# A change to a kernel

A Trainium2 kernel in Tile for eight cores. Each change is traced through the code before it is run; then its result is given, and at the end why.

## The inputs

From the reference program:

~~~python
kernel_name = 'mk_macaron_d1_jaxref_r2_50e679'
~~~

The reference program's inputs, by name, type and shape, before any split over the cores:

~~~text
L0_attn_x: bfloat16 [4, 4096, 512]
L0_attn_qkv_w: bfloat16 [1536, 512]
L0_attn_qkv_b: bfloat16 [1536]
L0_attn_rpb: bfloat16 [16, 25]
L0_attn_proj_w: bfloat16 [512, 512]
L0_attn_proj_b: bfloat16 [512]
L0_ffn_weight: bfloat16 [512, 512]
L0_ffn_bias: bfloat16 [512]
~~~

## The kernel

This version passes the check below.

~~~python
import concourse.bass as bass
from concourse import mybir
from concourse.libnrt import PhysicalAddress, get_dma_mask_from_physical, logical_to_physical_core_id
from concourse.masks import make_identity
A = mybir.AluOpType
F32 = mybir.dt.float32
BF = mybir.dt.bfloat16
I16 = mybir.dt.int16
ET = mybir.EngineType
ACT = mybir.ActivationFunctionType
AX = mybir.AxisListType.X
NTOK = 16384
OWN = 2048
HALO = 6
LOC = OWN + 2 * HALO
QH = 52
QP = 2 * QH
NB = 10
NBC = 6
KPAD = 2092
QPAD = NB * 2 * QP
SCALE = 32 ** -0.5
EPS = 1e-5
def input_shard_spec():
    return {}
def kernel(tc, ins, outs):
    nc = tc.nc
    xin = ins["L0_attn_x"].rearrange("b l d -> (b l) d")
    wqkv, bqkv = ins["L0_attn_qkv_w"], ins["L0_attn_qkv_b"]
    rpb, wp, bp = ins["L0_attn_rpb"], ins["L0_attn_proj_w"], ins["L0_attn_proj_b"]
    wf, bf = ins["L0_ffn_weight"], ins["L0_ffn_bias"]
    out = outs[0].rearrange("b l d -> (b l) d")
    pid = nc.partition_id()
    import contextlib
    with contextlib.ExitStack() as es:
        ec = es.enter_context
        const = ec(tc.sbuf_pool(name="const", bufs=1))
        big = ec(tc.sbuf_pool(name="big", bufs=1))
        wk = ec(tc.sbuf_pool(name="wk", bufs=2))
        wa = ec(tc.sbuf_pool(name="wa", bufs=3))
        sm = ec(tc.sbuf_pool(name="sm", bufs=6))
        cp = ec(tc.sbuf_pool(name="cp", bufs=2))
        xld = ec(tc.sbuf_pool(name="xld", bufs=4))
        pmm = ec(tc.psum_pool(name="pmm", bufs=2))
        ptr = ec(tc.psum_pool(name="ptr", bufs=2))
        psS = ec(tc.psum_pool(name="psS", bufs=2))
        pso = ec(tc.psum_pool(name="pso", bufs=2))
        def perm_view(ap):
            return ap.rearrange("p (b j) -> p j b", b=16)
        def jb(ap):
            return ap.rearrange("p (j b) -> p j b", b=16)
        ec(tc.manual_schedule(engines={ET.Pool}))
        gath = nc.dram_tensor("gath", [8, 8, 128, 1024], BF)
        wfn = cp.tile([128, 4, 512], BF, name="wn")
        for rt in range(4):
            nc.sync.dma_start(out=wfn[:, rt, :], in_=wf[:, :].rearrange("(b j) i -> j b i", j=32)[8 * rt:8 * rt + 8])
        xcur = {}
        def load_x(g):
            t = xld.tile([128, 2, 512], BF, name="xs")
            nc.sync.dma_start(out=t[:], in_=xin[bass.ds(pid * OWN + 256 * g, 256), :].rearrange("(p t) d -> p t d", t=2))
            xcur[g] = t
        load_x(0)
        xh = big.tile([12, 512], BF, name="xh")
        nc.sync.dma_start(out=xh[0:6, :], in_=xin[bass.ds((pid + 7) % 8 * OWN + (OWN - 6), 6), :])
        nc.sync.dma_start(out=xh[6:12, :], in_=xin[bass.ds((pid + 1) % 8 * OWN, 6), :])
        load_x(1)
        load_x(2)
        wqn = {}
        def load_wq(c):
            t = cp.tile([128, 4, 512], BF, name="wn")
            nc.scalar.dma_start(out=t[:], in_=wqkv[512 * c:512 * c + 512, :].rearrange("(t p) d -> p t d", p=128))
            wqn[c] = t
        load_wq(0)
        bq = const.tile([128, 12], BF, name="bq")
        nc.scalar.dma_start(out=bq[:], in_=bqkv[:].rearrange("(t p) -> p t", p=128))
        rp = const.tile([16, 25], BF, name="rp")
        nc.scalar.dma_start(out=rp[:], in_=rpb[:, :])
        brow = const.tile([128, 2, 512], BF, name="brow")
        nc.scalar.dma_start(out=brow[:, 0, :], in_=bf[:].unsqueeze(0).broadcast_to([128, 512]))
        nc.scalar.dma_start(out=brow[:, 1, :], in_=bp[:].unsqueeze(0).broadcast_to([128, 512]))
        ident = const.tile([128, 128], BF, name="ident")
        make_identity(nc, ident[:])
        mhalf = const.tile([128, 1], F32, name="mhalf")
        nc.vector.memset(mhalf[:], -0.5)
        bqf = const.tile([128, 12], F32, name="bqf")
        nc.vector.tensor_copy(bqf[:], bq[:])
        hb = const.tile([128, 512], BF, name="hb")
        xnT = big.tile([128, 4, KPAD], BF, name="xnT")
        QT = big.tile([128, 4, QPAD], BF, name="QT")
        KT = big.tile([128, 4, KPAD], BF, name="KT")
        aT = QT
        x1 = big.tile([128, 16, 512], BF, name="x1")
        x1h = big.tile([128, 512], BF, name="x1h")
        nc.gpsimd.memset(xnT[:, :, LOC:KPAD], 0.0)
        nc.gpsimd.memset(QT[:, :, OWN:QPAD], 0.0)
        nc.gpsimd.memset(KT[:, :, LOC:KPAD], 0.0)
        NV = 3
        vbuf = []
        for i in range(NV):
            vb = big.tile([128, 16, 33], BF, name=f"vb{i}")
            nc.gpsimd.memset(vb[:, :, 32:33], 1.0)
            vbuf.append(vb)
        NE = 6
        ebuf = []
        en = [0]
        for i in range(NE):
            eb = big.tile([128, 428], BF, name=f"eb{i}")
            nc.gpsimd.memset(eb[:, 416:428], 1.0)
            ebuf.append(eb)
        tmid = big.tile([128, 4, 4, QH], BF, name="tmid")
        tfull = big.tile([128, 4, 4, 6], BF, name="tfull")
        tfirst = big.tile([128, 4, 4, QH], BF, name="tfirst")
        tlast = big.tile([128, 4, 4, QH], BF, name="tlast")
        def tables():
            N = 128
            scr = [nc.dram_tensor(f"scr{k}", [16, 64, N], BF) for k in range(2)]
            er = const.tile([16, 2, N], BF, name="er")
            nc.vector.memset(er[:], 0.0)
            exr = const.tile([16, 25], BF, name="exr")
            nc.scalar.activation(exr[:], rp[:], ACT.Exp)
            rev = const.tile([16, 25], BF, name="rev")
            for idx in range(25):
                nc.vector.tensor_copy(rev[:, 24 - idx:25 - idx], exr[:, idx:idx + 1])
            nc.vector.tensor_copy(er[:, 0, 0:1], rev[:, 18:19])
            nc.vector.tensor_copy(er[:, 0, N - 12:N], rev[:, 6:18])
            nc.vector.tensor_copy(er[:, 1, 0:7], rev[:, 18:25])
            nc.vector.tensor_copy(er[:, 1, N - 18:N], rev[:, 0:18])
            for k in range(2):
                nc.scalar.dma_start(out=scr[k][:, :, :], in_=er[:, k, :].unsqueeze(1).broadcast_to([16, 64, N]))
            def toep(s, i0, n, j):
                flat = s[:, :, :].rearrange("h a n -> h (a n)")
                v = flat[:, 0:64 * (N - 1)].rearrange("h (p m) -> p h m", m=N - 1)
                return v[:, :, i0:i0 + n].rearrange("p (r j) m -> p r j m", j=4)[:, :, j, :]
            for j in range(4):
                for half in range(2):
                    nc.sync.dma_start(out=tmid[64 * half:64 * half + 64, j, :, :], in_=toep(scr[0], 0, QH, j))
                    nc.sync.dma_start(out=tfull[64 * half:64 * half + 64, j, :, :], in_=toep(scr[1], 14 * half, 6, j))
            pm = const.tile([128, 1], F32, name="pm")
            nc.gpsimd.memset(pm[:], 1.0)
            def keep(p0, lo, hi):
                nc.gpsimd.affine_select(out=pm[p0:p0 + 64, :], in_=pm[p0:p0 + 64, :], pattern=[[0, 1]], compare_op=A.is_ge,
                                        fill=0.0, base=-lo, channel_multiplier=1)
                nc.gpsimd.affine_select(out=pm[p0:p0 + 64, :], in_=pm[p0:p0 + 64, :], pattern=[[0, 1]], compare_op=A.is_ge,
                                        fill=0.0, base=hi, channel_multiplier=-1)
            keep(0, 6, 18)
            keep(64, 13, 25)
            return pm
        def tables2(pm):
            var = big.tile([128, 2, 16, 6], BF, name="var")
            nc.vector.tensor_scalar(var[:, 0, :, :], tfull[:].rearrange("p j r i -> p (j r) i"), pm[:, 0:1], None, A.mult)
            for half, i0 in ((0, 0), (1, 14)):
                nc.vector.tensor_copy(var[64 * half:64 * half + 64, 1, :, :],
                                      tmid[64 * half:64 * half + 64].rearrange("p j r i -> p (j r) i")[:, :, i0:i0 + 6])
            sel = big.tile([128, 16, 6], BF, name="sel")
            nc.sync.dma_start(out=sel[0:64, :, :], in_=var[0:64, bass.ds(pid % 2, 1), :, :].rearrange("p o c i -> p (o c) i"))
            nc.sync.dma_start(out=sel[64:128, :, :], in_=var[64:128, bass.ds((pid + 1) % 2, 1), :, :].rearrange("p o c i -> p (o c) i"))
            nc.vector.tensor_copy(tfirst[:], tmid[:])
            nc.vector.tensor_copy(tlast[:], tmid[:])
            nc.vector.tensor_copy(tfirst[0:64].rearrange("p j r i -> p (j r) i")[:, :, 0:6], sel[0:64, :, :])
            nc.vector.tensor_copy(tlast[64:128].rearrange("p j r i -> p (j r) i")[:, :, 14:20], sel[64:128, :, :])
        def quant(st, y, P, G, rstd=None, post=1.0, veng=None):
            veng = veng or nc.gpsimd
            ab = (wk if st else wa).tile([128, 2, 512], BF, name=f"ab{st}")
            yv = y[0:P, 0:G, :]
            amt = sm.tile([128, 2, 16], F32, name="am")
            am = amt[0:P, 0:G, :]
            nc.vector.tensor_reduce(am, yv.rearrange("p g (j b) -> p g b j", b=16), AX, A.max, apply_absolute_value=True)
            yield
            a = sm.tile([128, 2, 16], F32, name="a")
            av = a[0:P, 0:G, :]
            nc.vector.tensor_scalar(av, am, 1.0 / 7.5, 1e-30, A.mult, A.max)
            rf = sm.tile([128, 2, 16], F32, name="rf")
            nc.vector.reciprocal(rf[0:P, 0:G, :], av)
            d = sm.tile([128, 2, 16], BF, name="d")
            nc.vector.tensor_copy(d[0:P, 0:G, :], rf[0:P, 0:G, :])
            sb = sm.tile([128, 2, 16], BF, name="sb")
            sbv = sb[0:P, 0:G, :]
            yield
            v = wa.tile([128, 2, 512], BF, name=f"v{st}")
            for g in range(G):
                veng.tensor_tensor(jb(v[0:P, g, :]), jb(y[0:P, g, :]),
                                        d[0:P, g, :].unsqueeze(1).broadcast_to([P, 32, 16]), A.mult)
            yield
            if rstd is not None:
                s = sm.tile([128, 2, 16], F32, name="s")
                nc.gpsimd.tensor_tensor(s[0:P, 0:G, :], am, rstd[0:P, 0:G].unsqueeze(2).broadcast_to([P, G, 16]), A.mult)
                nc.gpsimd.tensor_scalar(sbv, s[0:P, 0:G, :], 1e-30, None, A.max)
            else:
                nc.gpsimd.tensor_scalar(sbv, av, post, None, A.mult)
            vv = v[0:P, 0:G, :]
            Mv = ab[0:P, 0:G, :]
            nc.vector.tensor_scalar(Mv.bitcast(I16), vv.bitcast(I16), 0x7f80, 0x40, A.bitwise_and, A.bitwise_or)
            nc.vector.tensor_scalar(Mv, Mv, 1.5, 16.0, A.max, A.mult)
            yield
            nc.vector.tensor_tensor(vv, vv, Mv, A.add)
            nc.vector.tensor_tensor(vv, vv, Mv, A.subtract)
            yield
            xd = v
            for g in range(G):
                nc.vector.tensor_tensor(jb(xd[0:P, g, :]), jb(v[0:P, g, :]),
                                        sb[0:P, g, :].unsqueeze(1).broadcast_to([P, 32, 16]), A.mult)
            yield
            return xd
        def run(*gens):
            live = [g for g in gens if g is not None]
            while live:
                for g in list(live):
                    try:
                        next(g)
                    except StopIteration:
                        live.remove(g)
        wfT = const.tile([128, 4, 512], BF, name="wfT")
        wqT = const.tile([128, 4, 1536], BF, name="wqT")
        wpT = const.tile([128, 4, 512], BF, name="wpT")
        def prep_wf(g):
            y = wk.tile([128, 2, 512], BF, name="y1")
            for u in range(2):
                nc.scalar.copy(jb(y[:, u, :]), perm_view(wfn[:, 2 * g + u, :]))
            yield
            wd = yield from quant(1, y, 128, 2, None, post=0.5, veng=nc.vector)
            for u in range(2):
                ps = ptr.tile([128, 4, 128], BF, name="tr")
                for k in range(4):
                    nc.tensor.transpose(ps[:, k, :], wd[:, u, 128 * k:128 * k + 128], ident[:])
                nc.scalar.copy(wfT[:, :, 128 * (2 * g + u):128 * (2 * g + u) + 128], ps[:])
                yield
        def prep_wq(c):
            if c:
                load_wq(c)
            for rt in range(4 * c, 4 * c + 4):
                src = wk.tile([128, 512], BF, name="wpm")
                nc.scalar.copy(jb(src[:]), perm_view(wqn[c][:, rt % 4, :]))
                ps = ptr.tile([128, 4, 128], BF, name="tr")
                for k in range(4):
                    nc.tensor.transpose(ps[:, k, :], src[:, 128 * k:128 * k + 128], ident[:])
                nc.scalar.copy(wqT[:, :, 128 * rt:128 * rt + 128], ps[:])
                yield
        bpe = const.tile([128, 512], BF, name="bpe")
        def prep_wp():
            wpn = cp.tile([128, 4, 512], BF, name="wn")
            for rt in range(4):
                nc.scalar.dma_start(out=wpn[:, rt, :], in_=wp[:, :].rearrange("(b j) i -> j b i", j=32)[8 * rt:8 * rt + 8])
            for rt in range(4):
                ps = ptr.tile([128, 4, 128], BF, name="tr")
                for k in range(4):
                    nc.tensor.transpose(ps[:, k, :], wpn[:, rt, 128 * k:128 * k + 128], ident[:])
                nc.scalar.copy(wpT[:, :, 128 * rt:128 * rt + 128], ps[:])
                yield
            bvb = wk.tile([128, 4, 128], BF, name="bvb")
            nc.gpsimd.tensor_copy(bvb[:], bq[:, 8:12].unsqueeze(2).broadcast_to([128, 4, 128]))
            ps = pmm.tile([128, 512], F32, name="mm")
            for k in range(4):
                nc.tensor.matmul(ps[:], lhsT=bvb[:, k, :], rhs=wpT[:, k, :], start=(k == 0), stop=(k == 3))
            nc.vector.tensor_tensor(jb(bpe[:]), jb(ps[:]), perm_view(brow[:, 1, :]), A.add)
            yield
        def rstd_from(vals, P, G, scale, eps):
            with tc.high_priority(offset=400):
                ve = sm.tile([128, 2], F32, name="ve")
                nc.gpsimd.tensor_scalar(ve[0:P, 0:G], vals, scale, eps, A.mult, A.add)
                rs = sm.tile([128, 2], F32, name="rs")
                nc.gpsimd.tensor_tensor(rs[0:P, 0:G], ve[0:P, 0:G], mhalf[0:P, 0:1].broadcast_to([P, G]), A.pow)
            return rs
        Q2 = 7.5 * 7.5
        def ffn_mm(st, xd, P, G):
            ps = ptr.tile([128, 4, 2, 128], BF, name="tr")
            for g in range(G):
                for k in range(4):
                    nc.tensor.transpose(ps[:, k, g, 0:P], xd[0:P, g, 128 * k:128 * k + 128], ident[0:P, 0:P])
            xT = wk.tile([128, 4, 2, 128], BF, name=f"xT{st}")
            with tc.high_priority(offset=300):
                nc.scalar.copy(xT[:, :, 0:G, 0:P], ps[:, :, 0:G, 0:P])
            yield
            for g in range(G):
                po = pmm.tile([128, 512], F32, name="mm")
                for k in range(4):
                    nc.tensor.matmul(po[0:P, :], lhsT=xT[:, k, g, 0:P], rhs=wfT[:, k, :], start=(k == 0), stop=(k == 3))
                yield g, po
        res = {}
        def A1(g, veng=None):
            halo = g < 0
            P, G = (12, 1) if halo else (128, 2)
            def src(u):
                return xh[:, :] if halo else xcur[g][:, u, :]
            mv = sm.tile([128, 2, 2], F32, name="mv")
            y = wa.tile([128, 2, 512], BF, name="y0")
            nm = sm.tile([128, 2], F32, name="nm")
            for u in range(G):
                st = sm.tile([128, 6], F32, name="st")
                nc.vector.bn_stats(st[0:P, :], src(u))
                nc.vector.bn_aggr(mv[0:P, u, :], st[0:P, :])
            nc.vector.tensor_scalar(nm[0:P, 0:G], mv[0:P, 0:G, 0], -1.0, None, A.mult)
            yield
            for u in range(G):
                nc.scalar.activation(jb(y[0:P, u, :]), perm_view(src(u)), ACT.Identity, bias=nm[0:P, u:u + 1])
            rs = rstd_from(mv[0:P, 0:G, 1], P, G, Q2, Q2 * EPS)
            yield
            xd = yield from quant(0, y, P, G, rs, veng=veng)
            res["A", g] = (xd, src)
        def A2(g):
            halo = g < 0
            P, G = (12, 1) if halo else (128, 2)
            xd, src = res.pop(("A", g))
            xb = wa.tile([128, 2, 512], BF, name="xb")
            for u in range(G):
                with tc.high_priority(offset=-300):
                    nc.gpsimd.tensor_tensor(jb(xb[0:P, u, :]), perm_view(src(u)), jb(hb[0:P, :]), A.add)
            sums = sm.tile([128, 2], F32, name="sums")
            ssq = sm.tile([128, 2], F32, name="ssq")
            nm2 = sm.tile([128, 2], F32, name="nm2")
            dsts = [x1h[0:P, :]] if halo else [x1[:, 2 * g + u, :] for u in range(G)]
            for it in ffn_mm(0, xd, P, G):
                if it is None:
                    yield
                    continue
                u, po = it
                with tc.high_priority(offset=300):
                    nc.vector.scalar_tensor_tensor(dsts[u], po[0:P, :], 1.0, xb[0:P, u, :], A.mult, A.add, accum_out=sums[0:P, u:u + 1])
                yield
            nc.vector.tensor_scalar(nm2[0:P, 0:G], sums[0:P, 0:G], -1.0 / 512, None, A.mult)
            for u in range(G):
                jk = wk.tile([128, 512], BF, name="jk")
                nc.scalar.activation(jk[0:P, :], dsts[u], ACT.Square, bias=nm2[0:P, u:u + 1], accum_out=ssq[0:P, u:u + 1])
            yield
            rs2 = rstd_from(ssq[0:P, 0:G], P, G, 1.0 / 512, EPS)
            yield
            xn = wk.tile([128, 2, 512], BF, name="xn")
            for u in range(G):
                with tc.high_priority(offset=300):
                    nc.vector.tensor_scalar(xn[0:P, u, :], dsts[u], nm2[0:P, u:u + 1], rs2[0:P, u:u + 1], A.add, A.mult)
            yield
            res["X", g] = (xn, dsts)
        def A3(g):
            halo = g < 0
            P, G = (12, 1) if halo else (128, 2)
            xn, dsts = res.pop(("X", g))
            ps = ptr.tile([128, 4, 2, 128], BF, name="tr")
            for u in range(G):
                for k in range(4):
                    nc.tensor.transpose(ps[:, k, u, 0:P], xn[0:P, u, 128 * k:128 * k + 128], ident[0:P, 0:P])
            if halo:
                nc.scalar.copy(xnT[:, :, 0:6], ps[:, :, 0, 0:6])
                nc.scalar.copy(xnT[:, :, OWN + 6:OWN + 12], ps[:, :, 0, 6:12])
            else:
                c = 6 + 256 * g
                with tc.high_priority(offset=300):
                    nc.scalar.copy(xnT[:, :, c:c + 256].rearrange("q k (p u) -> q k p u", u=2), ps[:].rearrange("q k u p -> q k p u"))
                for u in range(G):
                    with tc.high_priority(offset=-300):
                        nc.gpsimd.tensor_tensor(dsts[u], dsts[u], bpe[:], A.add)
            yield
        def B(g):
            c0, n = 6 + 256 * g, 256
            for r2 in range(2):
                ps = pmm.tile([128, 2, 256], F32, name="mm")
                for rr in range(2):
                    r = 2 * r2 + rr
                    for k in range(4):
                        nc.tensor.matmul(ps[:, rr, :], lhsT=wqT[:, k, 128 * r:128 * r + 128], rhs=xnT[:, k, c0:c0 + n],
                                         start=(k == 0), stop=(k == 3))
                for rr in range(2):
                    r = 2 * r2 + rr
                    with tc.high_priority(offset=300):
                        nc.scalar.activation(QT[:, r, c0 - 6:c0 - 6 + n], ps[:, rr, :], ACT.Identity, bias=bqf[:, r:r + 1])
                yield
                ps = pmm.tile([128, 2, 256], F32, name="mm")
                for rr in range(2):
                    r = 4 + 2 * r2 + rr
                    for k in range(4):
                        nc.tensor.matmul(ps[:, rr, :], lhsT=wqT[:, k, 128 * r:128 * r + 128], rhs=xnT[:, k, c0:c0 + n],
                                         start=(k == 0), stop=(k == 3))
                with tc.high_priority(offset=300):
                    nc.scalar.copy(KT[:, 2 * r2:2 * r2 + 2, c0:c0 + n], ps[:])
                yield
        def Bhalo():
            ps = pmm.tile([128, 4, 2, 6], F32, name="mm")
            for r in range(4):
                for e, c0 in enumerate((0, OWN + 6)):
                    for k in range(4):
                        nc.tensor.matmul(ps[:, r, e, :], lhsT=wqT[:, k, 512 + 128 * r:512 + 128 * r + 128],
                                         rhs=xnT[:, k, c0:c0 + 6], start=(k == 0), stop=(k == 3))
            for e, c0 in enumerate((0, OWN + 6)):
                nc.scalar.copy(KT[:, :, c0:c0 + 6], ps[:, :, e, :])
            yield
        def C(b):
            Es = []
            vbs = []
            for pr in range(2):
                q0 = QP * (2 * b + pr)
                vb = vbuf[(2 * b + pr) % NV]
                ps = pmm.tile([128, 512], F32, name="mm")
                for k in range(4):
                    for half in range(2):
                        s0 = q0 + QH * half
                        nc.tensor.matmul(ps[64 * half:64 * half + 64, :], lhsT=xnT[:, k, s0:s0 + 64],
                                         rhs=wqT[:, k, 1024:1536], start=(k == 0), stop=(k == 3))
                with tc.high_priority(offset=300):
                    nc.scalar.copy(vb[:, :, 0:32], ps[:].rearrange("p (h d) -> p h d", h=16))
                vbs.append(vb)
                yield
            for jp in range(2):
                sp = [psS.tile([128, 2, 4, QH], F32, name="S") for _ in range(2)]
                for pr in range(2):
                    for r in range(4):
                        for half in range(2):
                            s0 = QP * (2 * b + pr) + QH * half
                            for jj in range(2):
                                j = 2 * jp + jj
                                nc.tensor.matmul(sp[jj][64 * half:64 * half + 64, pr, r, :],
                                                 lhsT=KT[32 * j:32 * j + 32, r, s0:s0 + 64],
                                                 rhs=QT[32 * j:32 * j + 32, r, s0:s0 + QH], start=True, stop=True)
                yield
                for jj in range(2):
                    j = 2 * jp + jj
                    Ef = ebuf[en[0] % NE]
                    en[0] += 1
                    E = Ef[:, 0:416].rearrange("p (a r q) -> p a r q", a=2, r=4)
                    with tc.high_priority(offset=300):
                        nc.scalar.activation(E, sp[jj][:], ACT.Exp, scale=SCALE)
                    if b in (0, NB - 1):
                        for pr in range(2):
                            tab = tfirst if (b == 0 and pr == 0) else (tlast if (b == NB - 1 and pr == 1) else tmid)
                            nc.vector.tensor_tensor(E[:, pr], E[:, pr], tab[:, j], A.mult)
                    else:
                        with tc.high_priority(offset=300):
                            nc.vector.tensor_tensor(E, E, tmid[:, j].unsqueeze(1).broadcast_to([128, 2, 4, QH]), A.mult)
                    Es.append(Ef)
                    yield
            for pr in range(2):
                q0 = QP * (2 * b + pr)
                at = wk.tile([128, 16, 32], BF, name="at")
                for hf in range(2):
                    po = pso.tile([128, 8, 33], F32, name="po")
                    for hh in range(8):
                        h = 8 * hf + hh
                        j, r = h % 4, h // 4
                        for half in range(2):
                            e0 = QH * (4 * pr + r)
                            nc.tensor.matmul(po[64 * half:64 * half + 64, hh, :], lhsT=Es[j][64 * half:64 * half + 64, e0:e0 + 64],
                                             rhs=vbs[pr][64 * half:64 * half + 64, h, :], start=True, stop=True)
                    rc = sm.tile([128, 8], F32, name="rc")
                    with tc.high_priority(offset=300):
                        nc.vector.reciprocal(rc[:], po[:, :, 32])
                    with tc.high_priority(offset=300):
                        nc.vector.tensor_tensor(at[:, 8 * hf:8 * hf + 8, :], po[:, :, 0:32],
                                                rc[:].unsqueeze(2).broadcast_to([128, 8, 32]), A.mult)
                    yield
                ps2 = ptr.tile([128, 4, 128], BF, name="tr")
                for k in range(4):
                    nc.tensor.transpose(ps2[:, k, :], at[:, 4 * k:4 * k + 4, :].rearrange("p h d -> p (h d)"), ident[:])
                for half in range(2):
                    with tc.high_priority(offset=300):
                        nc.scalar.copy(aT[:, :, q0 + QH * half:q0 + QH * half + QH], ps2[:, :, 64 * half:64 * half + QH])
                yield
        def D1(t2, veng=None):
            G = 2
            sums = sm.tile([128, 2], F32, name="sums")
            ssq = sm.tile([128, 2], F32, name="ssq")
            nm2 = sm.tile([128, 2], F32, name="nm2")
            x2 = wa.tile([128, 2, 512], BF, name="x2")
            y = wk.tile([128, 2, 512], BF, name="y1")
            for g in range(G):
                t = 2 * t2 + g
                ps = pmm.tile([128, 512], F32, name="mm")
                for k in range(4):
                    nc.tensor.matmul(ps[:], lhsT=aT[:, k, 256 * t2 + g:256 * t2 + 256:2], rhs=wpT[:, k, :], start=(k == 0), stop=(k == 3))
                with tc.high_priority(offset=300):
                    nc.vector.scalar_tensor_tensor(x2[:, g, :], ps[:], 1.0, x1[:, t, :], A.mult, A.add, accum_out=sums[:, g:g + 1])
                yield
            nc.vector.tensor_scalar(nm2[:, 0:G], sums[:, 0:G], -1.0 / 512, None, A.mult)
            for g in range(G):
                nc.vector.tensor_scalar(y[:, g, :], x2[:, g, :], nm2[:, g:g + 1], None, A.add)
                jk = wk.tile([128, 512], BF, name="jk")
                nc.scalar.activation(jk[:], x2[:, g, :], ACT.Square, bias=nm2[:, g:g + 1], accum_out=ssq[:, g:g + 1])
            yield
            rs = rstd_from(ssq[:, 0:G], 128, G, Q2 / 512, Q2 * EPS)
            xd = yield from quant(1, y, 128, G, rs, veng=veng)
            for g in range(G):
                with tc.high_priority(offset=-300):
                    nc.gpsimd.tensor_tensor(x2[:, g, :], x2[:, g, :], hb[:], A.add)
            res["D", t2] = (xd, x2)
        def D2(t2):
            xd, x2 = res.pop(("D", t2))
            mine = cp.tile([128, 2, 512], BF, name="mine")
            for it in ffn_mm(1, xd, 128, 2):
                if it is None:
                    yield
                    continue
                g, po = it
                with tc.high_priority(offset=300):
                    nc.vector.tensor_tensor(mine[:, g, :].rearrange("p (b j) -> p j b", b=16), jb(po[:]), jb(x2[:, g, :]), A.add)
                yield
            to_rank0(t2, mine)
            yield
        last = {}
        def to_rank0(c, mine):
            if c < NBC:
                inc = cc.remote_dma_broadcast_einops(gath[c], mine[:].rearrange("p t d -> p (t d)"), remote_sem=cc.sems[c],
                                                     repeat="R p f -> S R p f")
                cc.wait_inc(cc.sems[c], inc, acquire=[gath[:, :, :, :]])
                rows = out[:, :].rearrange("(r c p t) d -> r c p (t d)", r=8, c=8, t=2)
                nc.sync.dma_start(out=rows[:, c], in_=gath[c])
                return
            last[c] = mine
            if c < 7:
                return
            for arm in tc.SwitchCoreId([ET.Pool, ET.SP]):
                rank, base = arm.logical % 8, arm.logical - arm.logical % 8
                pas = [PhysicalAddress.from_phys(logical_to_physical_core_id(base + r, arm.node_id_4), node_id=arm.node_id_4)
                       for r in range(8)]
                masks = [get_dma_mask_from_physical(p.phys, pas[0].phys) for p in pas]
                for c, mine in last.items():
                    if rank:
                        cc.remote_dma(gath[c, rank], mine[:].rearrange("p t d -> p (t d)"), remote_sem=cc.sems[c],
                                      pid=pas[0].pnc, routing_id=pas[0].rid, dma_engine_mask=masks[rank])
                    else:
                        rows = out[:, :].rearrange("(r c p t) d -> r c p (t d)", r=8, c=8, t=2)
                        nc.sync.dma_start(out=rows[0, c], in_=mine[:].rearrange("p t d -> p (t d)"))
                        cc.wait_inc(cc.sems[c], sum(m.bit_count() for m in masks[1:]), acquire=[gath[:, :, :, :]])
                        nc.sync.dma_start(out=rows[1:8, c], in_=gath[c, 1:8])
        def chain(*gens):
            for g in gens:
                yield from g
        run(prep_wf(0), prep_wf(1), A1(0, nc.vector), prep_wq(0))
        nc.gpsimd.tensor_scalar(jb(hb[:]), perm_view(brow[:, 0, :]), 0.5, None, A.mult)
        run(A1(1, nc.vector), prep_wq(1), prep_wq(2))
        pm = tables()
        run(A2(0), A1(-1), prep_wp())
        run(A1(2), chain(A2(-1), A3(-1)))
        bwin = {0: [0], 1: [1], 2: [2], 3: [3], 4: [4, 5], 5: [6], 6: [7], 7: [8, 9]}
        cc = ec(tc.collective(replica_groups=[list(range(8))], shared_outs=[gath[:, :, :, :]], sems=8))
        for s in range(2, 13):
            if s + 1 < 8:
                load_x(s + 1)
            gens = []
            if s < 10:
                gens.append(chain(A3(s - 2), B(s - 2)))
            if s == 12:
                gens += [D2(6), D2(7)]
            elif s >= 6:
                gens.append(D2(s - 6))
            if s == 11:
                gens += [D1(6, nc.vector), D1(7)]
            elif 5 <= s < 11:
                gens.append(D1(s - 5))
            if 3 <= s < 11:
                gens.append(chain(*[C(b) for b in bwin[s - 3]]))
            if s == 3:
                tables2(pm)
                run(Bhalo())
            if s < 9:
                gens.append(A2(s - 1))
            if s < 7:
                gens.append(A1(s + 1))
            run(*gens)
~~~

## The check

Each version is built for the chip and then run in the instruction-level simulator with its race detector on. The run must end, and the outputs must be finite and agree with the reference within bounds. A version can fail by a data race, a semaphore race, a deadlock, NaN or inf, wrong values, a read of memory that it has not written, or a refusal by the build. The simulator fills memory that was never written with NaN and refuses most reads of bytes that still belong to an earlier tile. Tile gives a tile its slot at its first write; tiles of one tag take their slots in the order in which the code first writes them, while other ready work may be reordered; a deadlock over slots is found when the kernel is built.

## Change 1, to the kernel above

~~~diff
--- before.py
+++ after.py
@@ -16,7 +16,6 @@
 QH = 52
 QP = 2 * QH
 NB = 10
-NBC = 6
 KPAD = 2092
 QPAD = NB * 2 * QP
 SCALE = 32 ** -0.5
@@ -38,9 +37,10 @@
         big = ec(tc.sbuf_pool(name="big", bufs=1))
         wk = ec(tc.sbuf_pool(name="wk", bufs=2))
         wa = ec(tc.sbuf_pool(name="wa", bufs=3))
+        w4 = ec(tc.sbuf_pool(name="w4", bufs=4))
         sm = ec(tc.sbuf_pool(name="sm", bufs=6))
         cp = ec(tc.sbuf_pool(name="cp", bufs=2))
-        xld = ec(tc.sbuf_pool(name="xld", bufs=4))
+        xld = ec(tc.sbuf_pool(name="xld", bufs=5))
         pmm = ec(tc.psum_pool(name="pmm", bufs=2))
         ptr = ec(tc.psum_pool(name="ptr", bufs=2))
         psS = ec(tc.psum_pool(name="psS", bufs=2))
@@ -160,7 +160,6 @@
             nc.vector.tensor_copy(tlast[64:128].rearrange("p j r i -> p (j r) i")[:, :, 14:20], sel[64:128, :, :])
         def quant(st, y, P, G, rstd=None, post=1.0, veng=None):
             veng = veng or nc.gpsimd
-            ab = (wk if st else wa).tile([128, 2, 512], BF, name=f"ab{st}")
             yv = y[0:P, 0:G, :]
             amt = sm.tile([128, 2, 16], F32, name="am")
             am = amt[0:P, 0:G, :]
@@ -176,7 +175,7 @@
             sb = sm.tile([128, 2, 16], BF, name="sb")
             sbv = sb[0:P, 0:G, :]
             yield
-            v = wa.tile([128, 2, 512], BF, name=f"v{st}")
+            v = (w4 if st else wa).tile([128, 2, 512], BF, name=f"v{st}")
             for g in range(G):
                 veng.tensor_tensor(jb(v[0:P, g, :]), jb(y[0:P, g, :]),
                                         d[0:P, g, :].unsqueeze(1).broadcast_to([P, 32, 16]), A.mult)
@@ -187,7 +186,10 @@
                 nc.gpsimd.tensor_scalar(sbv, s[0:P, 0:G, :], 1e-30, None, A.max)
             else:
                 nc.gpsimd.tensor_scalar(sbv, av, post, None, A.mult)
+            return v, sb
+        def quant2(v, sb, P, G):
             vv = v[0:P, 0:G, :]
+            ab = wk.tile([128, 2, 512], BF, name="M")
             Mv = ab[0:P, 0:G, :]
             nc.vector.tensor_scalar(Mv.bitcast(I16), vv.bitcast(I16), 0x7f80, 0x40, A.bitwise_and, A.bitwise_or)
             nc.vector.tensor_scalar(Mv, Mv, 1.5, 16.0, A.max, A.mult)
@@ -217,7 +219,8 @@
             for u in range(2):
                 nc.scalar.copy(jb(y[:, u, :]), perm_view(wfn[:, 2 * g + u, :]))
             yield
-            wd = yield from quant(1, y, 128, 2, None, post=0.5, veng=nc.vector)
+            v, sb = yield from quant(1, y, 128, 2, None, post=0.5, veng=nc.vector)
+            wd = yield from quant2(v, sb, 128, 2)
             for u in range(2):
                 ps = ptr.tile([128, 4, 128], BF, name="tr")
                 for k in range(4):
@@ -282,7 +285,7 @@
             def src(u):
                 return xh[:, :] if halo else xcur[g][:, u, :]
             mv = sm.tile([128, 2, 2], F32, name="mv")
-            y = wa.tile([128, 2, 512], BF, name="y0")
+            y = wk.tile([128, 2, 512], BF, name="y0")
             nm = sm.tile([128, 2], F32, name="nm")
             for u in range(G):
                 st = sm.tile([128, 6], F32, name="st")
@@ -294,13 +297,18 @@
                 nc.scalar.activation(jb(y[0:P, u, :]), perm_view(src(u)), ACT.Identity, bias=nm[0:P, u:u + 1])
             rs = rstd_from(mv[0:P, 0:G, 1], P, G, Q2, Q2 * EPS)
             yield
-            xd = yield from quant(0, y, P, G, rs, veng=veng)
+            v, sb = yield from quant(0, y, P, G, rs, veng=veng)
+            res["A1", g] = (v, sb, src)
+        def A1b(g):
+            P, G = (12, 1) if g < 0 else (128, 2)
+            v, sb, src = res.pop(("A1", g))
+            xd = yield from quant2(v, sb, P, G)
             res["A", g] = (xd, src)
         def A2(g):
             halo = g < 0
             P, G = (12, 1) if halo else (128, 2)
             xd, src = res.pop(("A", g))
-            xb = wa.tile([128, 2, 512], BF, name="xb")
+            xb = wk.tile([128, 2, 512], BF, name="xb")
             for u in range(G):
                 with tc.high_priority(offset=-300):
                     nc.gpsimd.tensor_tensor(jb(xb[0:P, u, :]), perm_view(src(u)), jb(hb[0:P, :]), A.add)
@@ -456,7 +464,7 @@
             sums = sm.tile([128, 2], F32, name="sums")
             ssq = sm.tile([128, 2], F32, name="ssq")
             nm2 = sm.tile([128, 2], F32, name="nm2")
-            x2 = wa.tile([128, 2, 512], BF, name="x2")
+            x2 = w4.tile([128, 2, 512], BF, name="x2")
             y = wk.tile([128, 2, 512], BF, name="y1")
             for g in range(G):
                 t = 2 * t2 + g
@@ -473,10 +481,14 @@
                 nc.scalar.activation(jk[:], x2[:, g, :], ACT.Square, bias=nm2[:, g:g + 1], accum_out=ssq[:, g:g + 1])
             yield
             rs = rstd_from(ssq[:, 0:G], 128, G, Q2 / 512, Q2 * EPS)
-            xd = yield from quant(1, y, 128, G, rs, veng=veng)
+            v, sb = yield from quant(1, y, 128, G, rs, veng=veng)
             for g in range(G):
                 with tc.high_priority(offset=-300):
                     nc.gpsimd.tensor_tensor(x2[:, g, :], x2[:, g, :], hb[:], A.add)
+            res["D1", t2] = (v, sb, x2)
+        def D1b(t2):
+            v, sb, x2 = res.pop(("D1", t2))
+            xd = yield from quant2(v, sb, 128, 2)
             res["D", t2] = (xd, x2)
         def D2(t2):
             xd, x2 = res.pop(("D", t2))
@@ -489,66 +501,61 @@
                 with tc.high_priority(offset=300):
                     nc.vector.tensor_tensor(mine[:, g, :].rearrange("p (b j) -> p j b", b=16), jb(po[:]), jb(x2[:, g, :]), A.add)
                 yield
-            to_rank0(t2, mine)
-            yield
-        last = {}
-        def to_rank0(c, mine):
-            if c < NBC:
-                inc = cc.remote_dma_broadcast_einops(gath[c], mine[:].rearrange("p t d -> p (t d)"), remote_sem=cc.sems[c],
-                                                     repeat="R p f -> S R p f")
-                cc.wait_inc(cc.sems[c], inc, acquire=[gath[:, :, :, :]])
-                rows = out[:, :].rearrange("(r c p t) d -> r c p (t d)", r=8, c=8, t=2)
-                nc.sync.dma_start(out=rows[:, c], in_=gath[c])
-                return
-            last[c] = mine
-            if c < 7:
-                return
+            pending[t2] = mine
+            yield
+        pending = {}
+        def send():
+            rows = out[:, :].rearrange("(r c p t) d -> r c p (t d)", r=8, c=8, t=2)
             for arm in tc.SwitchCoreId([ET.Pool, ET.SP]):
                 rank, base = arm.logical % 8, arm.logical - arm.logical % 8
                 pas = [PhysicalAddress.from_phys(logical_to_physical_core_id(base + r, arm.node_id_4), node_id=arm.node_id_4)
                        for r in range(8)]
                 masks = [get_dma_mask_from_physical(p.phys, pas[0].phys) for p in pas]
-                for c, mine in last.items():
+                for c, mine in pending.items():
                     if rank:
                         cc.remote_dma(gath[c, rank], mine[:].rearrange("p t d -> p (t d)"), remote_sem=cc.sems[c],
                                       pid=pas[0].pnc, routing_id=pas[0].rid, dma_engine_mask=masks[rank])
                     else:
-                        rows = out[:, :].rearrange("(r c p t) d -> r c p (t d)", r=8, c=8, t=2)
+                        if c == 0:
+                            cc.wait_entry_barrier(synchronizes=[gath[:, :, :, :]])
                         nc.sync.dma_start(out=rows[0, c], in_=mine[:].rearrange("p t d -> p (t d)"))
                         cc.wait_inc(cc.sems[c], sum(m.bit_count() for m in masks[1:]), acquire=[gath[:, :, :, :]])
                         nc.sync.dma_start(out=rows[1:8, c], in_=gath[c, 1:8])
+            pending.clear()
         def chain(*gens):
             for g in gens:
                 yield from g
-        run(prep_wf(0), prep_wf(1), A1(0, nc.vector), prep_wq(0))
+        run(prep_wf(0), prep_wf(1), chain(A1(0, nc.vector), A1b(0)), prep_wq(0))
         nc.gpsimd.tensor_scalar(jb(hb[:]), perm_view(brow[:, 0, :]), 0.5, None, A.mult)
-        run(A1(1, nc.vector), prep_wq(1), prep_wq(2))
+        run(chain(A1(1, nc.vector), A1b(1)), prep_wq(1), prep_wq(2))
         pm = tables()
         run(A2(0), A1(-1), prep_wp())
-        run(A1(2), chain(A2(-1), A3(-1)))
-        bwin = {0: [0], 1: [1], 2: [2], 3: [3], 4: [4, 5], 5: [6], 6: [7], 7: [8, 9]}
+        run(A1(2), chain(A1b(-1), A2(-1), A3(-1)))
         cc = ec(tc.collective(replica_groups=[list(range(8))], shared_outs=[gath[:, :, :, :]], sems=8))
-        for s in range(2, 13):
-            if s + 1 < 8:
-                load_x(s + 1)
-            gens = []
-            if s < 10:
-                gens.append(chain(A3(s - 2), B(s - 2)))
-            if s == 12:
-                gens += [D2(6), D2(7)]
-            elif s >= 6:
-                gens.append(D2(s - 6))
-            if s == 11:
-                gens += [D1(6, nc.vector), D1(7)]
-            elif 5 <= s < 11:
-                gens.append(D1(s - 5))
-            if 3 <= s < 11:
-                gens.append(chain(*[C(b) for b in bwin[s - 3]]))
-            if s == 3:
+        bat = {2: [0], 3: [1], 4: [2], 5: [3], 6: [4, 5], 7: [6], 8: [7], 9: [8, 9]}
+        for s in range(1, 13):
+            if s + 2 < 8:
+                load_x(s + 2)
+            if s == 2:
                 tables2(pm)
                 run(Bhalo())
-            if s < 9:
-                gens.append(A2(s - 1))
-            if s < 7:
-                gens.append(A1(s + 1))
+            gens = []
+            if 1 <= s <= 8:
+                gens.append(chain(A3(s - 1), B(s - 1)))
+            gens += [D2(t) for t in {6: [0], 7: [1], 8: [2], 9: [3], 10: [4], 11: [5, 6], 12: [7]}.get(s, [])]
+            if s in bat:
+                gens.append(chain(*[C(b) for b in bat[s]]))
+            if s <= 7:
+                gens.append(A2(s))
+            gens += [D1b(t) for t in {5: [0], 6: [1], 7: [2], 8: [3], 9: [4], 10: [5], 11: [7]}.get(s, [])]
+            if s + 1 <= 7:
+                gens.append(A1b(s + 1))
+            if 4 <= s <= 9:
+                gens.append(D1(s - 4))
+            if s == 10:
+                gens += [chain(D1(6, nc.vector), D1b(6)), D1(7)]
+            if s + 2 <= 7:
+                gens.append(A1(s + 2))
             run(*gens)
+            if pending:
+                send()
~~~

### Trace

1. Diff, in order.
 - `NBC` goes.
 - New pool `w4` (bufs=4). `xld` goes from 4 to 5 slots.
 - `quant` loses `ab`. Its `v1` tile moves to `w4`, and it now returns `v, sb`.
 - New `quant2` holds the rounding and uses tag `M` in `wk` (2 slots).
 - `prep_wf` calls both halves.
 - `y0` and `xb` move from `wa` (3) to `wk` (2).
 - `A1` is split into `A1`/`A1b` and `D1` into `D1`/`D1b`, joined through `res`. `x2` moves to `w4`.
 - `D2` stores `pending[t2] = mine`. `send()` replaces `to_rank0`: every chunk goes by `cc.remote_dma` to rank 0 inside `SwitchCoreId`, with `wait_entry_barrier` on rank 0 at c == 0.
 - The main loop starts at s=1 with new step maps.

2. Names. `NBC`, `bwin`, `last` and `to_rank0` have no remaining use. `quant2` takes `v, sb, P, G` and defines `vv` and `Mv` itself. `cc` is bound before the first `send()` at s=6. `pending` is bound at definition time, and `pending.clear()` stands after the arm loop, so every arm sees the same chunks.

3. Space, in bytes per partition; a [128,2,512] BF tile is 2048.
 - Removed: `ab0` 3 slots, `ab1` 2, one slot each of `y0` and `xb`: −7.
 - Added: `v1` +1, `x2` +1, `M` +2, `xs` +1: +5.
 - Net is −4096, so the pools shrink.

4. Producer before consumer, A side. Before the loop: A1, A1b for 0 and 1, A2(0), A1(-1), A1(2), A1b(-1), A2(-1), A3(-1).
 - s=1: A3(0), B(0), A2(1), A1b(2), A1(3). A1(3) reads `xcur[3]`, loaded by `load_x(s + 2)` at the top of that trip.
 - s=5: A2(5), A1b(6), A1(7) with x7 loaded there.
 - s=7: A2(7). s=8: A3(7).
 Each `res.pop` key was set in an earlier `run`. `bpe`, read in A3(0), is written by `prep_wp` two runs before. `xs` slot for x5 (s=3) was x0's, whose last reader is A2(0), already emitted. x7 takes x2's slot, last read by A2(2) at s=2.

5. Attention moved one step earlier: are its keys ready? C(b) reads `xnT`/`KT` up to column 104(2b+1)+52+64.
 - C(0) at s=2: 220. A3(0)/B(0) at s=1 fill to 262, and `run(Bhalo())` precedes the gens of s=2 for columns 0–5, with A3(-1) earlier.
 - C(5) at s=6: 1260; group 4 finished at s=5 gives 1286. This is the tightest margin, 26 columns.
 - C(7) at s=8: 1676, against 1798 filled at s=7.
 - C(8), C(9) at s=9: all eight groups are done at s=8, and the padding is memset.
 `tables2(pm)` now runs at s=2 before C(0), and `tmid`, `tfull` and `pm` come from `tables()` before the loop.

6. `aT = QT`: can B overwrite attention output, or D1 read raw Q? B(s-1) writes columns from 256(s-1); at s=5 that is 1024, while C(3) writes 624–831. They are disjoint. D1(t) at s=t+4 reads 256t to 256t+255.
 - D1(0) at s=4 needs 255, C(1) at s=3 reached 415.
 - D1(3) at s=7 needs 1023, C(4) at s=6 reached 1039.
 - D1(4) at s=8 needs 1279, C(6) at s=7 reached 1455.
 - D1(5) at s=9 needs 1535, C(7) reached 1663.
 - D1(6) and D1(7) run at s=10 after C(9).

7. D side keys. D1(0) s=4, D1b(0) s=5, D2(0) s=6. D1(5) s=9, D1b(5) s=10, D2(5) s=11. D1(6) with D1b(6) chained at s=10, D2(6) s=11. D1(7) s=10, D1b(7) s=11, D2(7) s=12. None is missing.

8. Slots of `v0` (3), since its life spans three steps. Order is g = 0, 1, −1, 2, 3, 4... The fifth tile, A1(3) at s=1, takes the halo's slot, read before the loop; the slot of A1(1) has its last readers, A2(1)'s transposes, in the same run. Does the order cycle? A2(1) emits all transposes on its first `next`; A1(3) writes `v0` only on its fifth. The readers come first, and they do not depend on A1(3). A1(4) at s=2 takes A1(1)'s slot, read at s=1. A1(5) at s=3 takes A1(2)'s, read at s=2. No circular wait.

9. `v1` (4): wf0, wf1, D1(0).... D1(t) takes D1(t−4)'s slot. D1(7) at s=10 needs D1(3)'s, last read by D2(3) at s=9. `x2` has the same distance: D1(7) takes D1(3)'s, read in D2(3). `sb` (6): at most two new per step, read one step later, so reuse comes about three steps on.

10. `M` (2 slots) with three users in the first run. `prep_wf(0)` and `prep_wf(1)` write `M` on their fifth `next` and last read it on the sixth; A1b(0) writes `M` on its sixth, after prep_wf(0) in that round. The slot's readers precede in code order. At s=10, D1b(5) uses `M` on its first two turns; D1b(6) comes many turns later. `y0` and `xb` live inside one generator, one per step in the loop.

11. `mine` (2). s=11 makes tiles 5 and 6: tile 5 takes 3's slot (sent at s=9), tile 6 takes 4's (sent at s=10). Tile 7 at s=12 takes 5's, sent at the end of s=11. `send()` stands after each `run`, so the reader always precedes the reuse. Is the outgoing remote read covered before the Vector write? The tile is passed as `mine[:]` to `cc.remote_dma`, an access that Tile records. The passing code reused `mine` after the broadcast form, though never after `cc.remote_dma` in an arm. How an arm's release is made is not in the printed lines.

12. Transfers. Chunk c uses `cc.sems[c]`, one use each, eight sems. Rank 0 waits for the sum of mask bits of ranks 1–7 before reading `gath[c, 1:8]`. The Trainium skill warns in its DMA page that two transfers in flight on one semaphore let a partial count pass; here all seven senders of one c add up to exactly the full count, so only complete arrival meets the wait, and other chunks count elsewhere. Each `gath[c, rank]` is written once, so there is no reuse of DRAM. `gath[c, 0]` is unwritten and unread, since rank 0 stores its `mine` straight to `rows[0, c]`.

13. Ranks 1–7 no longer write `out`. In the code that passes, chunks 6 and 7 were already stored on rank 0 alone, so the comparison rests on that core. Rank 0 covers r = 0..7 for c = 0..7.

14. Entry barrier. Formerly the first collective operation was the broadcast, with no explicit wait in the kernel, so the sending call took the barrier itself. Now peers first call `cc.remote_dma` at c=0, and rank 0, which only receives, has `cc.wait_entry_barrier(...)` at c == 0. All arms thus meet it in the same block. Whether the builder keeps that state per arm is not printed.

15. Cross-core cycle? Rank 0 blocks at s=6 until peers send chunk 0. Peers wait on nothing from rank 0 but its entry into the collective, made before the loop. On rank 0, Pool work after the block is delayed, not needed by peers.

16. Weighing. The column margins, slot reuse and counts all close. The riskiest new access is `mine` and the barrier inside arms; `send()` after `run(*gens)` and the `c == 0` barrier line cover them as far as the print shows. A pass is expected, with a data race or build refusal in the arms as the residual risk.

Verdict before the run: it passes the check (chance of passing: 77 in 100).

### Result

The version passed the check.

## Why change 1 passed

A near version deadlocked:

~~~text
concourse.bass_interp.DeadlockException: Deadlock detected!
Tile x2_6644 (needed by I-6651, InstTensorScalarPtr from kernel.py::474) is waiting for a slot of tag 'x2' (without tag= or offset=, a tile's tag is its name) of pool 'wa' (bufs=3); all of that tag's slots are held by x2_4587, x2_5538, x2_6633.
Tile mm_6672 (needed by I-6673, InstMatmult from kernel.py::278) is waiting for a slot of tag 'mm' (without tag= or offset=, a tile's tag is its name) of pool 'pmm' (bufs=2); all of that tag's slots are held by mm_6646, mm_6666.
If the tiles on a line above must be live at the same time, raise bufs= for their tag or give some of them another tag.
[cut]
~~~

From that version to this one:

~~~diff
--- before.py
+++ after.py
@@ -38,4 +38,5 @@
         wk = ec(tc.sbuf_pool(name="wk", bufs=2))
         wa = ec(tc.sbuf_pool(name="wa", bufs=3))
+        w4 = ec(tc.sbuf_pool(name="w4", bufs=4))
         sm = ec(tc.sbuf_pool(name="sm", bufs=6))
         cp = ec(tc.sbuf_pool(name="cp", bufs=2))
@@ -175,5 +176,5 @@
             sbv = sb[0:P, 0:G, :]
             yield
-            v = wa.tile([128, 2, 512], BF, name=f"v{st}")
+            v = (w4 if st else wa).tile([128, 2, 512], BF, name=f"v{st}")
             for g in range(G):
                 veng.tensor_tensor(jb(v[0:P, g, :]), jb(y[0:P, g, :]),
@@ -464,5 +465,5 @@
             ssq = sm.tile([128, 2], F32, name="ssq")
             nm2 = sm.tile([128, 2], F32, name="nm2")
-            x2 = wa.tile([128, 2, 512], BF, name="x2")
+            x2 = w4.tile([128, 2, 512], BF, name="x2")
             y = wk.tile([128, 2, 512], BF, name="y1")
             for g in range(G):
~~~

The easiest place to break was the slot count of tag `x2`. D1(t) first writes its `x2` at s=t+4, except D1(7), which starts with D1(6) at s=10. Its last read is the Vector add into `mine` in D2(t), normally at s=t+6. At s=10 the tiles of D1(4), D1(5), D1(6) and D1(7) overlap.

`x2 = w4.tile(...)`, with `w4` at bufs=4, gives D1(7) the slot of D1(3), last read by D2(3) at s=9.

The near version left `x2` in `wa` with three slots. By emission order `x2_6644` is D1(7)'s tile, and since the tiles of a tag are first written in code order, the three holders are those just before it: D1(4), D1(5) and D1(6). D1(7) then needs D1(4)'s slot, which D2(4) still reads in the same run.

D2(4) spends its first turn on transposes. D1(7) takes `mm` tiles on its first two turns, and their evacuations into `x2_6644` cannot run. Those are likely `mm_6646` and `mm_6666`, which fill `pmm`. D2(4)'s second `po`, likely `mm_6672`, gets no slot, so the read that would free D1(4)'s `x2` never comes. That is the cycle.

The other line that differs moves `v1`, which the printed lines of the message do not name. With three slots D1(7) would take D1(4)'s `v1`, whose last readers are D2(4)'s transposes, emitted on its first turn.

The rule comes from the message: a tag's tiles live together need that many slots. The kernel before the change got by with three, because D1 ran one step before D2; at s=11 only 5, 6 and 7 overlapped.

The trace in hindsight. Step 9 decided it: "D1(7) takes D1(3)'s, read in D2(3)"; recounted, that read is at s=9, one step before D1(7). Step 16 ranked `mine` and the barrier as riskier; the near run points at `x2`.

Step 4's "Each `res.pop` key was set in an earlier `run`" is false for chained generators such as A2(-1) and A3(-1), whose keys are set earlier in the same run; the order still holds.

Two statements of step 15 are false, though its conclusion that there is no cycle stands: "Rank 0 blocks at s=6 until peers send chunk 0" and "Pool work after the block is delayed". Here `cc.wait_inc` without `block_collective=True` executes nothing and holds no engine; this core's later accesses of `gath`, here the store of `gath[c, 1:8]`, wait for the count.

Steps 11 and 14 left the arm's release of `mine` and the barrier's state per arm to lines not printed, and 14's statement that the sending call took the barrier itself is a guess. The pass settles both for this check only; a chip is not run.

To carry over. When a software pipeline gains a stage between a tile's first write and its last read, count the tag's live tiles at the step that starts two of them, and see whether the stalled writer holds PSUM slots that the freeing reader needs.
